# A change to a kernel

A Trainium2 kernel in Tile for eight cores. Each change is traced through the code before it is run; then its result is given, and at the end why.

## The inputs

From the reference program:

~~~python
kernel_name = 'mk_cond_resid_d4_seqx_r4_5e9815'
~~~

The reference program's inputs, by name, type and shape, before any split over the cores:

~~~text
x: bfloat16 [64, 64, 256]
cond_1024: bfloat16 [64, 256]
L0_cond_Wx: bfloat16 [256, 256]
L0_cond_Wh: bfloat16 [256, 256]
L0_cond_b: bfloat16 [256]
L1_cond_WQ_w: bfloat16 [256, 1024]
L1_cond_WQ_b: bfloat16 [1024]
L1_cond_WK_w: bfloat16 [256, 1024]
L1_cond_WK_b: bfloat16 [1024]
L1_cond_WV_w: bfloat16 [256, 1024]
L1_cond_WV_b: bfloat16 [1024]
L1_cond_WO_w: bfloat16 [1024, 256]
L1_cond_WO_b: bfloat16 [256]
L2_cond_Wx: bfloat16 [256, 1024]
L2_cond_Wh: bfloat16 [256, 1024]
L2_cond_b: bfloat16 [1024]
L3_cond_Wx: bfloat16 [256, 256]
L3_cond_Wh: bfloat16 [256, 256]
L3_cond_b: bfloat16 [256]
~~~

## The kernel

This version passes the check below. Parts that the changes do not touch are left out, as marked.

~~~python
import bisect
from concourse import mybir
from concourse.masks import make_identity
F = mybir.dt.float32
B = mybir.dt.bfloat16
AF = mybir.ActivationFunctionType
OP = mybir.AluOpType
AX = mybir.AxisListType
ET = mybir.EngineType
T = 64
NB = 8
ABLK = [(0, 4), (4, 8), (8, 16), (16, 32), (32, 48), (48, 64)]
OBLK = [(0, 16), (16, 32), (32, 48), (48, 56), (56, 60), (60, 62), (62, 63), (63, 64)]
S3 = [0, 4, 8, 16, 24, 32, 40, 48, 52, 56, 58, 60, 61, 62, 63, 64]
LAT = {("P", "A"): .178, ("P", "D"): .178, ("A", "P"): .175, ("A", "D"): .153, ("A", "A"): .2, ("A", "G"): .18,
       ("D", "P"): .15, ("D", "A"): .137, ("D", "D"): .132, ("D", "G"): .17, ("G", "P"): .2, ("G", "D"): .2,
       ("G", "A"): .2, ("G", "G"): .2, ("P", "P"): 0.0, ("P", "G"): .2}
class Plan:
    def __init__(self, nbank):
        self.busy = {e: [] for e in "PADG"}
        self.wr = {}
        self.rd = {}
        self.xb = {}
        self.banks = [[] for _ in range(nbank)]
        self.ops = []
        self.log = None
    def ready(self, key, t):
        self.wr[key] = (t, None)
    def when(self, eng, dur, r=(), w=(), x=None, after=0.0, pad=0.0):
        lat = lambda e: 0.0 if e is None else LAT[(e, eng)] + (pad if e != eng or eng in "AD" else 0.0)
        t = after
# ... lines 32 to 41 left out
        return self.fit(eng, t, dur, x)
    def op(self, eng, dur, fn, r=(), w=(), x=None, after=0.0, pad=0.0):
        t = self.when(eng, dur, r, w, x, after, pad)
        e = t + dur
        iv = self.busy[eng]
        bisect.insort(iv, (t, e))
        undo = [(iv, (t, e))]
        if x:
            lst = self.xb.setdefault(x, [])
            ent = (t, e, eng)
            bisect.insort(lst, ent)
            undo.append((lst, ent))
        sav = []
        for k in r:
            d = self.rd.setdefault(k, {})
            sav.append((d, eng, d.get(eng)))
            d[eng] = max(d.get(eng, 0.0), e)
        sw = []
        for k in w:
            sw.append((k, self.wr.get(k), self.rd.get(k)))
            self.wr[k] = (e, eng)
            self.rd[k] = {}
        rec = (t, len(self.ops), fn)
        self.ops.append(rec)
        if self.log is not None:
            self.log.append((undo, sav, sw))
        return t, e
    def fit(self, eng, t, dur, x):
        iv = self.busy[eng]
        while True:
# ... lines 72 to 92 left out
    def group(self, place):
        t = 0.0
        while True:
# ... lines 96 to 126 left out
            t = max(best, s + 0.05)
def tp(n, cols):
    return n * max(.0272, cols * .000834)
def ta(n, psum=True):
    return (.053 if psum else .095) + n * .000833
def td(n, fast=False):
    return .07 + n * (.00053 if fast else .00105)
def tg(n):
    return .09 + n * .0022
def input_shard_spec():
    s = ("core_a", "core_b", "hbm")
    return {"x": (s, None, None), "cond_1024": (s, None)}
def kernel(tc, ins, outs):
    nc = tc.nc
    pe, act, dve, pool, sp = nc.tensor, nc.scalar, nc.vector, nc.gpsimd, nc.sync
    out = outs[0]
    P = Plan(3)
    def mm(o, l, r, start=False):
        return pe.matmul(o, l, r, start=start, stop=True, skip_group_check=True)
    with (
        tc.tile_pool(name="cst", bufs=1) as cst,
        tc.psum_pool(name="pp", bufs=1) as pp,
    ):
        def sb(name, shape, dt):
            return cst.tile(shape, dt, name=name)
        every = [sb(f"every{b}", [128, 8, 256], B) for b in range(len(OBLK))]
        with tc.collective(replica_groups=[list(range(8))], shared_outs=[e[0:(b - a) * NB] for e, (a, b) in zip(every, OBLK)],
                           sems=len(OBLK)) as cc:
            b03 = sb("b03", [4, 128], B)
            brow = sb("brow", [34, 128], B)
            crow = sb("crow", [8, 256], B)
            warm = sb("warm", [128, 1], F)
            xr = sb("xr", [128, 4, 256], B)
            xv = ins["x"].rearrange("n (b t) d -> b t n d", b=4)
            def bload(eng, dst, nm):
                eng.dma_start(out=dst, in_=ins[nm].rearrange("(c p) -> c p", p=128))
            def xload(b):
                sp.dma_start(out=xr[:, b, :], in_=xv[b])
            def wload(eng, name, k, m):
                w = sb("w_" + name, [128, k, m], B)
                eng.dma_start(out=w[:], in_=ins[name].rearrange("(k p) m -> p k m", p=128))
                return w
            boff = {}
            o = 0
            for nm, n in [("L1_cond_WK_b", 8), ("L1_cond_WQ_b", 8), ("L1_cond_WV_b", 8), ("L1_cond_WO_b", 2), ("L2_cond_b", 8)]:
                boff[nm] = o
                o += n
            I = sb("I", [128, 128], B)
            E2 = sb("E2", [128, 2], B)
            Kb = sb("Kb", [128, 8, T + 2, NB], B)
            D0 = [sb(f"D0{i}", [128, 16, 2], F) for i in range(2)]
            D1 = [sb(f"D1{i}", [128, 16, 2], F) for i in range(2)]
            pbuf = [sb(f"pbuf{i}", [128, 128], B) for i in range(2)]
            maskf = sb("maskf", [128, 8], F)
            mt = sb("mt", [128, 16, 8], F)
            Sel = sb("Sel", [128, 24, 2, 64], B)
            avx = sb("avx", [128, 8 * 130], B)
            H0, H2, H3 = (sb(n, [128, 2, T, NB], B) for n in ("H0", "H2", "H3"))
            with tc.manual_schedule():
                dve.memset(warm[:], 0.0)
                make_identity(nc, I[:])
                W0x = wload(act, "L0_cond_Wx", 2, 256)
                W0h = wload(act, "L0_cond_Wh", 2, 256)
                bload(act, b03[2:4, :], "L3_cond_b")
                act.activation(warm[:], warm[:], AF.Sigmoid)
                xload(0)
                bload(sp, b03[0:2, :], "L0_cond_b")
                sp.dma_start(out=crow[:], in_=ins["cond_1024"][:, :])
                for nm, n in [("L1_cond_WK_b", 8), ("L1_cond_WQ_b", 8)]:
                    bload(sp, brow[boff[nm]:boff[nm] + n, :], nm)
                for nm, n in [("L1_cond_WV_b", 8), ("L1_cond_WO_b", 2), ("L2_cond_b", 8)]:
                    bload(act, brow[boff[nm]:boff[nm] + n, :], nm)
                WK = wload(sp, "L1_cond_WK_w", 2, 1024)
                WQ = wload(sp, "L1_cond_WQ_w", 2, 1024)
                WV = wload(sp, "L1_cond_WV_w", 2, 1024)
                WO = wload(sp, "L1_cond_WO_w", 8, 256)
                xload(1)
                W2x = wload(sp, "L2_cond_Wx", 2, 1024)
                W2h = wload(sp, "L2_cond_Wh", 2, 1024)
                xload(2)
                xload(3)
                W3x = wload(sp, "L3_cond_Wx", 2, 256)
                W3h = wload(sp, "L3_cond_Wh", 2, 256)
                for d in D0:
# ... lines 211 to 217 left out
                for q in pbuf:
                    dve.memset(q[:], 0.0)
                for h in (H0, H2, H3):
                    dve.memset(h[:], 0.0)
                pool.memset(mt[:], 0.0)
                pool.affine_select(out=mt[:], in_=mt[:], compare_op=OP.not_equal, fill=1.0, base=0,
                                   pattern=[[-8, 16], [-1, 8]], channel_multiplier=1)
                pool.memset(Sel[:], 0.0)
                pool.affine_select(out=Sel[:], in_=Sel[:], compare_op=OP.not_equal, fill=1.0, base=0,
                                   pattern=[[-2, 24], [-1, 2], [0, 64]], channel_multiplier=1)
                pool.memset(avx[:], 0.0)
            xT = sb("xT", [128, 2, T, NB], B)
            b03T = sb("b03T", [128, 4], B)
            bT = sb("bT", [128, 34], B)
            bF = sb("bF", [128, 34], F)
            cT = sb("cT", [128, 2, NB], B)
            X1, X2, X3, X4 = (sb(n, [128, 2, T, NB], B) for n in ("X1", "X2", "X3", "X4"))
            akx = sb("akx", [128, 8, NB, 2], B)
            Y = sb("Y", [128, 256], B)
            def two(name, shape, dt):
                return [sb(f"{name}{i}", shape, dt) for i in range(2)]
            Q_ = two("Q", [128, 8, 128], B)
            prod_ = two("prod", [128, 3, 8, 128], B)
            V_ = two("V", [128, 3, 8, 128], B)
            att_ = two("att", [128, 8, 128], B)
            SS_ = two("SS", [128, 4, 16], F)
# ... lines 244 to 249 left out
            pT_ = two("pT", [128, 128], B)
            pax_ = two("pax", [128, NB, 16], B)
            PA_ = two("PA", [128, 128], B)
            gf_ = two("gf", [128, 2, 8], F)
            go_ = two("go", [128, 2, 8], F)
            xo_ = [sb(f"xo{b}", [128, 256], B) for b in range(len(OBLK))]
            P03 = pp.tile([128, 4, 16 * NB], F, name="P03")
            GFO = pp.tile([128, 4, 16 * NB], F, name="GFO")
            GI = pp.tile([128, 2, 32 * NB], F, name="GI")
            GG = pp.tile([128, 2, 32 * NB], F, name="GG")
            CT = pp.tile([128, 2, 64], F, name="CT")
            AT = [pp.tile([128, 512], F, name=f"at{i}") for i in range(3)]
            for k, t in [("x0", 3.0), ("c", 3.6), ("b03", 4.2), ("W0x", 3.8), ("W0h", 4.5), ("b", 6.0), ("WK", 7.4), ("WQ", 8.8),
                         ("WV", 10.2), ("WO", 11.8), ("W2x", 13.6), ("W2h", 15.2), ("x1", 12.1), ("W3x", 16.2), ("W3h", 16.6),
                         ("x2", 15.5), ("x3", 15.7), ("I", 2.4), ("Sel", 9.2), ("mt", 3.2), ("avx", 10.2)]:
                P.ready(k, t)
            def bcast(t, off, n, w):
                return t[:, off:off + n].unsqueeze(2).broadcast_to([128, n, w])
            def at_group(steps, pad=.05):
                def place(t):
                    fill, s, e, last = [], None, 0.0, {}
                    for eng, dur, fn, r, w in steps:
                        aft = t
                        for en, x in last.items():
                            aft = max(aft, x + (LAT[(en, eng[0])] + pad if en == "P" and eng != "P" else 0.0))
                        if len(eng) > 1:
                            ends = [P.when(g, d, r, w, None, aft, pad) + d for g, d in zip(eng, dur)]
                            i = 0 if ends[0] <= ends[1] + .1 else 1
                            eng, dur, fn = eng[i], dur[i], fn[i]
                        a, b = P.op(eng, dur, (lambda fn=fn, fill=fill: fn(AT[fill[0]])), r, w, after=aft, pad=pad)
                        last[eng] = b
                        s = a if s is None else min(s, a)
                        e = max(e, b)
                    return s - .02, e + .2, fill
                P.group(place)
            def keys(nm, ts, *rest):
                return [(nm, t) + rest for t in ts]
            def xtrans(b):
                def f1(bk):
                    for c in range(2):
                        mm(bk[:, c * 128:(c + 1) * 128], xr[:, b, c * 128:(c + 1) * 128], I[:], start=(c == 0))
                def f2(bk):
                    dve.tensor_copy(xT[:, :, b * 16:(b + 1) * 16, :], bk[:, 0:256].rearrange("p (c t n) -> p c t n", c=2, n=NB))
                at_group([("P", .14, f1, [f"x{b}", "I"], []), ("D", td(256), f2, [], keys("xT", range(b * 16, b * 16 + 16)))])
            def rows_T(src, k, dst, key, dkey, nch=1):
                def f1(bk):
                    for c in range(nch):
                        mm(bk[:, c * k:(c + 1) * k], src[:, c * 128:(c + 1) * 128], I[0:k, 0:k], start=(c == 0))
                def f2(bk):
                    dve.tensor_copy(dst, bk[:, 0:nch * k])
                at_group([("P", .06, f1, [key, "I"], []), ("D", td(nch * k), f2, [], [dkey])])
            rows_T(crow, 8, cT[:].rearrange("p c n -> p (c n)"), "c", "cT", 2)
            xtrans(0)
            rows_T(b03, 4, b03T[:], "b03", "b03T")
            def ring(Pt, c0, nch, size, t0, t1):
                s = (t0 % size) * NB
                return Pt[:, c0:c0 + nch, s:s + (t1 - t0) * NB]
            def rkeys(R, ts):
                return [(R[4], t % R[2]) for t in ts]
            def reseed(R, bt, off, bk, t0, t1):
                Pt, c0, size, nch, nm = R
                P.op("D", td(nch * 8 * (t1 - t0)),
                     lambda: dve.tensor_copy(ring(Pt, c0, nch, size, t0, t1), bcast(bt, off, nch, (t1 - t0) * NB)),
                     [bk], rkeys(R, range(t0, t1)), x=nm[0], pad=.03)
            def proj(R, W, wk_, col, X, xk, t0, t1, coff=0):
                Pt, c0, size, _, nm = R
                def f():
                    for m in range(2):
                        for k in range(2):
                            mm(ring(Pt, c0 + coff + m, 1, size, t0, t1), W[:, k, col + m * 128:col + (m + 1) * 128], X[:, k, t0:t1, :])
                P.op("P", tp(4, (t1 - t0) * 8), f, [wk_] + keys(xk, range(t0, t1)), rkeys(R, range(t0, t1)), x=nm[0], pad=.03)
            def rec(R, W, wk_, col, Hs, hk, t, end, coff=0, sub=None, pad=0.0):
                Pt, c0, size, _, nm = R
                te = t + 1 if t == 0 else min(t + 4, end)
                def f():
                    for m in range(2):
                        for k in range(2):
                            mm(ring(Pt, c0 + coff + m, 1, size, t, te), W[:, k, col + m * 128:col + (m + 1) * 128],
                               cT[:, k, :] if t == 0 else Hs[:, k, t - 1:te - 1, :])
                P.op("P", tp(4, 8), f, [wk_, "cT" if t == 0 else (hk, t - 1)] + [(nm, u % size) for u in range(t, te)],
                     [(nm, t % size, coff)], x=nm[0], pad=pad)
            R0 = (P03, 0, 16, 2, ("P03", 0))
            R3 = (P03, 2, 16, 2, ("P03", 2))
            RF = (GFO, 0, 16, 4, ("GFO", 0))
            RI = (GI, 0, 32, 2, ("GI", 0))
            RG = (GG, 0, 32, 2, ("GG", 0))
            def seed(Pt, bt, off, n, w, bk, ws, x):
                P.op("P", .23, lambda: mm(Pt[:], I[:], bcast(bt, off, n, w), start=True), [bk, "I"], ws, x=x)
            l0n = [0]
            def l0_until(t):
                while l0n[0] <= min(t, T - 1):
                    s = l0n[0]
                    if s == 0:
                        seed(P03, b03T, 0, 4, 128, "b03T", rkeys(R0, range(16)) + rkeys(R3, range(16)), "P03")
                    if s % 8 == 0:
                        if s >= 16:
                            reseed(R0, b03T, 0, "b03T", s, s + 8)
                        proj(R0, W0x, "W0x", 0, xT, "xT", s, s + 8)
                    rec(R0, W0h, "W0h", 0, H0, "H0", s, s // 8 * 8 + 8)
                    P.op("A", ta(16), lambda s=s: act.activation(H0[:, :, s, :], ring(P03, 0, 2, 16, s, s + 1), AF.Tanh),
                         [(("P03", 0), s % 16, 0)], [("H0", s), (("P03", 0), s % 16)], x="P03")
                    l0n[0] += 1
            def cond_proj(W, wk_, nm, readers):
                def f(bk):
                    mm(bk[:, 0:64], I[:], bcast(bT, boff[nm], 8, NB), start=True)
                    for c in range(8):
                        for k in range(2):
                            mm(bk[:, c * 8:c * 8 + 8], W[:, k, c * 128:(c + 1) * 128], cT[:, k, :])
                at_group([("P", tp(17, 8), f, [wk_, "bT", "cT", "I"], [])] + readers)
            def a_setup_k():
                cond_proj(WK, "WK", "L1_cond_WK_b", [
                    ("D", td(128), lambda bk: dve.tensor_tensor(
                        akx[:].rearrange("p c n g -> p (c n) g"), bk[:, 0:64].unsqueeze(2).broadcast_to([128, 64, 2]),
                        E2[:].unsqueeze(1).broadcast_to([128, 64, 2]), OP.mult), [], ["akx"])])
            def a_setup_v():
                def cp(bk, g):
                    q = slice(g * 64, (g + 1) * 64)
                    dst = avx[q, :].rearrange("p (c x) -> p c x", x=130)[:, :, 0:128].rearrange("p c (n h) -> p c n h", h=16)[:, :, :, g]
                    act.activation(dst, bk[q, 0:64].rearrange("p (c n) -> p c n", n=NB), AF.Copy)
                cond_proj(WV, "WV", "L1_cond_WV_b", [
                    ("A", ta(64), lambda bk, g=g: cp(bk, g), [], ["avx"]) for g in range(2)])
                at_group([("P", tp(1, 256), lambda bk, c=c: mm(bk[:, 0:256], avx[:, c * 128:(c + 1) * 128], WO[:, c, :], start=(c == 0)),
                           ["avx", "WO"], []) for c in range(8)] + [
                          ("A", ta(256), lambda bk: act.activation(Y[:], bk[:, 0:256], AF.Copy), [], ["Y"])])
            def attn_block(b):
                t0, t1 = ABLK[b]
                nt = t1 - t0
                CB = nt * NB
                R = slice(0, CB)
                z = b % 2
                k0 = 0 if b == 0 else t0 + 1
                k1 = min(t1 + 1, T)
                kw = (k1 - k0) * NB
                cg = 32 // nt
                early = b < 3
                slack = -.2 if early else .6
                Q, prod, V, att, p = Q_[z], prod_[z], V_[z], att_[z], pbuf[z]
                SS, sm, mx, sd, e1, e2, su = (q[z][R] for q in (SS_, sm_, mx_, sd_, e1_, e2_, su_))
                pT, pax, PA = pT_[z], pax_[z][R], PA_[z]
                mk = maskf[R].unsqueeze(2).broadcast_to([CB, NB, 16])
                def tn(ap):
                    return ap.rearrange("p c (t n) -> p c t n", n=NB)
                def vec(n, fast, f, r, w, pd=.04):
                    dD, dG = td(n, fast), tg(n)
                    eD = P.when("D", dD, r, w, None, 0.0, pd) + dD
                    eG = P.when("G", dG, r, w, None, 0.0, pd) + dG
                    if eG <= eD + slack:
                        P.op("G", dG, lambda: f(pool), r, w, pad=pd)
                    else:
                        P.op("D", dD, lambda: f(dve), r, w, pad=pd)
                vec(2 * kw, True, lambda e: e.tensor_tensor(X1[:, :, k0:k1, :], xT[:, :, k0:k1, :], H0[:, :, k0:k1, :], OP.add),
                    keys("xT", range(k0, k1)) + keys("H0", range(k0, k1)), keys("X1", range(k0, k1)))
                for c0 in range(0, 8, cg):
                    cs = range(c0, c0 + cg)
                    sl = slice(c0, c0 + cg)
                    for isk in (True, False):
# ... lines 406 to 409 left out
                        if early:
                            def f0(bk, bo=bo, wd=wd, c0=c0):
                                mm(bk[:, 0:cg * wd], I[:], bcast(bT, boff[bo] + c0, cg, wd), start=True)
                            steps = [("P", tp(1, cg * wd), f0, xk if b else xk[:3], [])]
# ... lines 414 to 416 left out
                            def f1(bk, i=i, c=c, W=W, ta_=ta_, tb_=tb_, wd=wd):
                                for k in range(2):
                                    mm(bk[:, i * wd:(i + 1) * wd], W[:, k, c * 128:(c + 1) * 128], X1[:, k, ta_:tb_, :],
                                       start=(not early and i == 0 and k == 0))
                            steps.append(("P", tp(2, wd), f1, xk, []))
                        if early:
                            def f2(bk, isk=isk, ta_=ta_, tb_=tb_, wd=wd, sl=sl):
                                dst = Kb[:, sl, ta_ + 1:tb_ + 1, :] if isk else tn(Q[:, sl, R])
                                act.activation(dst, bk[:, 0:cg * wd].rearrange("p (c t n) -> p c t n", c=cg, n=NB), AF.Copy)
                            def f3(bk, isk=isk, ta_=ta_, tb_=tb_, wd=wd, sl=sl):
                                dst = Kb[:, sl, ta_ + 1:tb_ + 1, :] if isk else tn(Q[:, sl, R])
                                dve.tensor_copy(dst, bk[:, 0:cg * wd].rearrange("p (c t n) -> p c t n", c=cg, n=NB))
                            steps.append(("AD", (ta(cg * wd), td(cg * wd)), (f2, f3), [], sum(wks, [])))
                        else:
                            for i, c in enumerate(cs):
                                def f2(bk, i=i, c=c, isk=isk, ta_=ta_, tb_=tb_, wd=wd, bo=bo):
                                    dst = Kb[:, c, ta_ + 1:tb_ + 1, :] if isk else Q[:, c, R].rearrange("p (t n) -> p t n", n=NB)
                                    act.activation(dst, bk[:, i * wd:(i + 1) * wd].rearrange("p (t n) -> p t n", n=NB), AF.Identity,
                                                   bias=bF[:, boff[bo] + c:boff[bo] + c + 1])
                                def f3(bk, i=i, c=c, isk=isk, ta_=ta_, tb_=tb_, wd=wd, bo=bo):
                                    dst = Kb[:, c, ta_ + 1:tb_ + 1, :] if isk else Q[:, c, R].rearrange("p (t n) -> p t n", n=NB)
                                    dve.tensor_scalar(dst, bk[:, i * wd:(i + 1) * wd].rearrange("p (t n) -> p t n", n=NB),
                                                      bF[:, boff[bo] + c:boff[bo] + c + 1], None, OP.add)
                                steps.append(("AD", (ta(wd) + .095, td(wd)), (f2, f3), ["bF"], wks[i]))
                        at_group(steps)
                    for j in range(3):
                        vec(cg * CB, True, lambda e, j=j, sl=sl: e.tensor_tensor(
                            tn(prod[:, j, sl, R]), tn(Q[:, sl, R]), Kb[:, sl, t0 + j:t1 + j, :], OP.mult),
                            [("Q", z, c) for c in cs] + [("K", c, t) for c in cs for t in range(t0 + j - 1, t1 + j - 1)],
                            [("prod", z, j, c) for c in cs])
                if b == 0:
                    a_setup_k()
                def fs(bk, j, cs):
                    Sj = bk[R, 0:48].rearrange("p (j h) -> p j h", j=3)
                    Sa = bk[R, 64:192].rearrange("p (n h) -> p n h", n=NB)
                    for c in cs:
                        if j == 3:
                            mm(Sa[:, :, 2 * c:2 * c + 2], Q[:, c, R], akx[:, c, :, :], start=(c == 0))
                        else:
                            mm(Sj[:, j, 2 * c:2 * c + 2], prod[:, j, c, R], E2[:])
                allp = [("prod", z, j, c) for j in range(3) for c in range(8)]
                steps = [("P", tp(4, 8), lambda bk, j=j, c0=c0: fs(bk, j, range(c0, c0 + 4)),
                          ["akx"] + [("Q", z, c) for c in range(8)] + ([] if early else allp)
                          if j == 3 else [("prod", z, j, c) for c in range(c0, c0 + 4)], [])
                         for j in (3, 0, 1, 2) for c0 in (0, 4)]
                steps += [("D", td(128), lambda bk: dve.tensor_tensor(sm, bk[R, 64:192].rearrange("p (n h) -> p n h", n=NB), mk, OP.mult),
                           ["maskf"], [("sm", z)]),
                          ("A", ta(48), lambda bk: act.activation(SS[:, 0:3, :], bk[R, 0:48].rearrange("p (j h) -> p j h", j=3), AF.Copy),
                           [], [("SS", z)])]
                at_group(steps)
                def D(n, f, r, w):
                    P.op("D", td(n), f, [(k, z) for k in r], [(k, z) for k in w], pad=.03)
                D(128, lambda: dve.tensor_reduce(SS[:, 3, :], sm.rearrange("p n h -> p h n"), AX.X, OP.add), ["sm"], ["SS3"])
                D(64, lambda: dve.tensor_reduce(mx, SS.rearrange("p j h -> p h j"), AX.X, OP.max), ["SS", "SS3"], ["mx"])
                D(64, lambda: dve.tensor_tensor(sd, SS, mx.unsqueeze(1).broadcast_to([CB, 4, 16]), OP.subtract), ["SS", "SS3", "mx"], ["sd"])
                P.op("A", ta(64, False), lambda: act.activation(e2, sd, AF.Sigmoid, scale=-1.0), [("sd", z)], [("e2", z)], pad=.03)
                P.op("D", .48, lambda: dve.reciprocal(e1, e2), [("e2", z)], [("e1", z)], pad=.03)
                D(64, lambda: dve.tensor_reduce(su, e1.rearrange("p j h -> p h j"), AX.X, OP.add), ["e1"], ["su"])
# ... lines 475 to 479 left out
                          ("D", td(CB), lambda bk: dve.tensor_copy(pT[:, R], bk[0:128, R]), [], [("pT", z)])])
# ... lines 481 to 484 left out
                        def f1(bk, j=j, cs=cs):
                            for i, c in enumerate(cs):
                                mm(bk[:, i * CB:(i + 1) * CB], Sel[:, j * 8 + c, :, :].rearrange("p g d -> p (g d)"), pT[:, R], start=(i == 0))
                        def f2(bk, j=j, sl=sl):
                            dve.tensor_tensor(tn(V[:, j, sl, R]), bk[:, 0:cg * CB].rearrange("p (c t n) -> p c t n", c=cg, n=NB),
                                              Kb[:, sl, t0 + j:t1 + j, :], OP.mult)
# ... lines 491 to 504 left out
                def fo(bk, c):
                    for m in range(2):
                        mm(bk[:, m * CB:(m + 1) * CB], WO[:, c, m * 128:(m + 1) * 128], att[:, c, R], start=(c == 0 and m == 0))
                def fo2(bk):
                    for m in range(2):
                        mm(bk[:, m * CB:(m + 1) * CB], Y[:, m * 128:(m + 1) * 128], PA[:, R])
                if nt == 4:
                    def fov(bk, j, cs):
                        for c in cs:
                            for m in range(2):
                                mm(bk[:, m * CB:(m + 1) * CB], WO[:, c, m * 128:(m + 1) * 128], V[:, j, c, R], start=(j == 0 and c == 0 and m == 0))
                    steps = [("P", tp(8, CB), lambda bk, j=j, c0=c0: fov(bk, j, range(c0, c0 + 4)),
                              ["WO"] + [("V", z, j, c) for c in range(c0, c0 + 4)], []) for j in range(3) for c0 in (0, 4)]
                else:
                    aw = [("att", z, c) for c in range(8)]
                    steps = [("P", tp(2, CB), lambda bk, c=c: fo(bk, c), ["WO", ("PA", z)] + aw, []) for c in range(8)]
                steps += [("P", tp(2, CB), fo2, ["Y", ("PA", z)], [])]
                for m in range(2):
                    def fx(bk, m=m):
                        dve.scalar_tensor_tensor(X2[:, m, t0:t1, :], bk[:, m * CB:(m + 1) * CB].rearrange("p (t n) -> p t n", n=NB),
                                                 bF[:, boff["L1_cond_WO_b"] + m:boff["L1_cond_WO_b"] + m + 1], X1[:, m, t0:t1, :], OP.add, OP.add)
                    steps += [("D", td(CB), fx, ["bF"] + keys("X1", range(t0, t1)), keys("X2" if m else "X2a", range(t0, t1)))]
                at_group(steps)
            BL2 = boff["L2_cond_b"]
            def l2_unit(t0, t1):
                if t0 == 0:
                    seed(GFO, bT, BL2 + 2, 4, 128, "bT", rkeys(RF, range(16)), "GFO")
                    seed(GI, bT, BL2 + 0, 2, 256, "bT", rkeys(RI, range(32)), "GI")
                    seed(GG, bT, BL2 + 6, 2, 256, "bT", rkeys(RG, range(32)), "GG")
                if t0 >= 16:
                    reseed(RF, bT, BL2 + 2, "bT", t0, t1)
                if t0 >= 32:
                    reseed(RI, bT, BL2 + 0, "bT", t0, t1)
                    reseed(RG, bT, BL2 + 6, "bT", t0, t1)
                proj(RF, W2x, "W2x", 256, X2, "X2", t0, t1)
                proj(RI, W2x, "W2x", 0, X2, "X2", t0, t1)
                proj(RG, W2x, "W2x", 768, X2, "X2", t0, t1)
                proj(RF, W2x, "W2x", 512, X2, "X2", t0, t1, coff=2)
            def un(ap):
                return ap.rearrange("p (c n) -> p c n", c=2)
            def l2_step(t):
                z = t % 2
                D, E, gf, go = D0[z], D1[z], gf_[z], go_[z]
                c_new = CT[:, z, 0:32].rearrange("p (u s) -> p u s", s=2)
                c_old = CT[:, 1 - z, 0:32].rearrange("p (u s) -> p u s", s=2)
                tcn = CT[:, z, 32:48]
                def gate(R, col, coff, fn, w):
                    nm = R[4]
                    rec(R, W2h, "W2h", col, H2, "H2", t, 4 if t < 4 else t // 8 * 8 + 8, coff=coff)
                    P.op("A", ta(16), fn, [(nm, t % R[2], coff)], w + [(nm, t % R[2], "x", coff)], x=nm[0])
                    for k in ([(nm, t % R[2])] if not (R is RF and coff == 0) else []):
                        P.rd.setdefault(k, {})["A"] = max(P.rd.get(k, {}).get("A", 0.0), P.wr[(nm, t % R[2], "x", coff)][0])
                gate(RF, 256, 0, lambda: act.activation(gf[:], ring(GFO, 0, 2, 16, t, t + 1), AF.Sigmoid), [("gf", z)])
                if t > 0:
                    P.op("D", td(16), lambda: dve.tensor_tensor(E[:, :, 1], gf[:].rearrange("p c n -> p (c n)"), c_old[:, :, 1], OP.mult),
                         [("gf", z), ("c", 1 - z)], [("fc", z)])
                gate(RI, 0, 0, lambda: act.activation(un(D[:, :, 1]), ring(GI, 0, 2, 32, t, t + 1), AF.Sigmoid), [("gi", z)])
                gate(RG, 768, 0, lambda: act.activation(un(E[:, :, 0]), ring(GG, 0, 2, 32, t, t + 1), AF.Tanh), [("gg", z)])
                gate(RF, 512, 2, lambda: act.activation(go[:], ring(GFO, 2, 2, 16, t, t + 1), AF.Sigmoid), [("go", z)])
                aft = P.wr[("fc", z)][0] + .206 if t > 0 else 0.0
                P.op("D", .116, lambda: dve.tensor_tensor_scan(CT[:, z, 0:32], D[:].rearrange("p u s -> p (u s)"),
                                                             E[:].rearrange("p u s -> p (u s)"), 0.0, OP.mult, OP.add),
                     [("gi", z), ("gg", z), ("fc", z)], [("c", z)], after=aft)
                P.op("A", ta(16), lambda: act.activation(tcn, c_new[:, :, 1], AF.Tanh), [("c", z)], [("tc", z)])
                return P.op("D", td(16), lambda: dve.tensor_tensor(H2[:, :, t, :], go[:], un(tcn), OP.mult),
                            [("go", z), ("tc", z)], [("H2", t)])[0]
            def l3_proj(t0, t1):
                late = t1 > 52
                n = 16 * (t1 - t0)
                P.op("D" if late else "G", td(n, True) if late else tg(n),
                     lambda: (dve if late else pool).tensor_tensor(X3[:, :, t0:t1, :], X2[:, :, t0:t1, :], H2[:, :, t0:t1, :], OP.add),
                     keys("X2", range(t0, t1)) + keys("H2", range(t0, t1)), keys("X3", range(t0, t1)), pad=.03)
                if t0 >= 16:
                    reseed(R3, b03T, 2, "b03T", t0, t1)
                proj(R3, W3x, "W3x", 0, X3, "X3", t0, t1)
            def l3_step(t):
                rec(R3, W3h, "W3h", 0, H3, "H3", t, min(q for q in S3 if q > t), pad=.03)
                P.op("A", ta(16), lambda: act.activation(H3[:, :, t, :], ring(P03, 2, 2, 16, t, t + 1), AF.Tanh),
                     [(("P03", 2), t % 16, 0)], [("H3", t), (("P03", 2), t % 16)], x="P03", pad=.03)
            def out_block(b):
                t0, t1 = OBLK[b]
                ts = range(t0, t1)
                n = (t1 - t0) * NB
                late = t1 > 56
                xo = xo_[b]
                P.op("D" if late else "G", td(2 * n, True) if late else tg(2 * n),
                     lambda: (dve if late else pool).tensor_tensor(X4[:, :, t0:t1, :], X3[:, :, t0:t1, :], H3[:, :, t0:t1, :], OP.add),
                     keys("X3", ts) + keys("H3", ts), keys("X4", ts), pad=.03)
                def f1(bk):
                    for c in range(2):
                        mm(bk[0:n, c * 128:(c + 1) * 128], X4[:, c, t0:t1, :].rearrange("p t n -> p (t n)"), I[:], start=(c == 0))
                at_group([("P", .14, f1, keys("X4", ts) + ["I"], []),
                          ("D", td(256), lambda bk: dve.tensor_copy(xo[0:n], bk[0:n, 0:256]), [], [("xo", b)])], pad=.03)
                P.op("G", .3, lambda: cc.remote_dma_broadcast_einops(every[b][0:n], xo[0:n], remote_sem=cc.sems[b], repeat="R p f -> S p R f"),
                     [("xo", b)], [], pad=.05)
            l0_until(4)
            rows_T(brow, 34, bT[:], "b", "bT")
            P.op("D", td(34, True), lambda: dve.tensor_copy(bF[:], bT[:]), ["bT"], ["bF"])
            P.op("D", .16, lambda: dve.tensor_reduce(maskf[:], mt[:].rearrange("p t n -> p n t"), AX.X, OP.max), ["mt"], ["maskf"])
            xdone = [1]
            s3i = 0
            ob = 0
            for b, (t0, t1) in enumerate(ABLK):
                if b > 0:
                    ahead = ABLK[min(b + 1, len(ABLK) - 1)][1]
                    for xb in range(xdone[0], min(ahead // 16 + 1, 4)):
                        xtrans(xb)
                    xdone[0] = max(xdone[0], min(ahead // 16 + 1, 4))
                    l0_until(ahead)
                attn_block(b)
                if b == 0:
                    l0_until(ABLK[1][1])
                for u in range(t0, t1, 8):
                    l2_unit(u, min(u + 8, t1))
                    for t in range(u, min(u + 8, t1)):
                        l2_step(t)
                nb = ABLK[b - 1][1] if b > 0 else 0
                lim = nb if b < len(ABLK) - 1 else T
                while s3i < len(S3) - 1 and S3[s3i + 1] <= lim:
                    l3_proj(S3[s3i], S3[s3i + 1])
# ... lines 625 to 635 left out
            for b, (a, e) in enumerate(OBLK):
                R = slice(0, (e - a) * NB)
# ... lines 638 to 645 left out
~~~

## The check

Each version is built for the chip and then run in the instruction-level simulator with its race detector on. The run must end, and the outputs must be finite and agree with the reference within bounds. A version can fail by a data race, a semaphore race, a deadlock, NaN or inf, wrong values, a read of memory that it has not written, or a refusal by the build. The simulator fills memory that was never written with NaN and refuses most reads of bytes that still belong to an earlier tile. Tile gives a tile its slot at its first write; tiles of one tag take their slots in the order in which the code first writes them, while other ready work may be reordered; a deadlock over slots is found when the kernel is built. The race detector takes semaphore waits and drains, with what follows from them, as order. Queue order serves between TensorE's matmuls and transposes, except in the row-tile case below; on another engine it does not order a compute instruction's write after an earlier compute instruction's read, whatever the distance. It also counts as data races, when nothing orders them, two engines on one PSUM bank and 32-partition quadrant, reads included; two matmuls from different row tiles of one tiling mode into one bank and quadrant; and two Pool instructions in which different Q7 cores both read or both write the same 16 partitions, the cores being counted from each operand's start partition. A wait on an engine's compute instruction covers its earlier compute instructions. Most reads of SBUF or PSUM bytes last written under another tensor's name are refused, padding included.

## Change 1, to the kernel above

~~~diff
--- before.py
+++ after.py
@@ -9,7 +9,7 @@
 ET = mybir.EngineType
 T = 64
 NB = 8
-ABLK = [(0, 4), (4, 8), (8, 16), (16, 32), (32, 48), (48, 64)]
+ABLK = [(0, 8), (8, 16), (16, 32), (32, 48), (48, 64)]
 OBLK = [(0, 16), (16, 32), (32, 48), (48, 56), (56, 60), (60, 62), (62, 63), (63, 64)]
 S3 = [0, 4, 8, 16, 24, 32, 40, 48, 52, 56, 58, 60, 61, 62, 63, 64]
 LAT = {("P", "A"): .178, ("P", "D"): .178, ("A", "P"): .175, ("A", "D"): .153, ("A", "A"): .2, ("A", "G"): .18,
@@ -140,7 +140,7 @@
     nc = tc.nc
     pe, act, dve, pool, sp = nc.tensor, nc.scalar, nc.vector, nc.gpsimd, nc.sync
     out = outs[0]
-    P = Plan(3)
+    P = Plan(4)
     def mm(o, l, r, start=False):
         return pe.matmul(o, l, r, start=start, stop=True, skip_group_check=True)
     with (
@@ -152,8 +152,8 @@
         every = [sb(f"every{b}", [128, 8, 256], B) for b in range(len(OBLK))]
         with tc.collective(replica_groups=[list(range(8))], shared_outs=[e[0:(b - a) * NB] for e, (a, b) in zip(every, OBLK)],
                            sems=len(OBLK)) as cc:
-            b03 = sb("b03", [4, 128], B)
-            brow = sb("brow", [34, 128], B)
+            b0 = sb("b0", [2, 128], B)
+            brow = sb("brow", [36, 128], B)
             crow = sb("crow", [8, 256], B)
             warm = sb("warm", [128, 1], F)
             xr = sb("xr", [128, 4, 256], B)
@@ -168,11 +168,11 @@
                 return w
             boff = {}
             o = 0
-            for nm, n in [("L1_cond_WK_b", 8), ("L1_cond_WQ_b", 8), ("L1_cond_WV_b", 8), ("L1_cond_WO_b", 2), ("L2_cond_b", 8)]:
+            for nm, n in [("L1_cond_WK_b", 8), ("L1_cond_WQ_b", 8), ("L1_cond_WV_b", 8), ("L1_cond_WO_b", 2), ("L2_cond_b", 8), ("L3_cond_b", 2)]:
                 boff[nm] = o
                 o += n
             I = sb("I", [128, 128], B)
-            E2 = sb("E2", [128, 2], B)
+            E2 = sb("E2", [128, 32], B)
             Kb = sb("Kb", [128, 8, T + 2, NB], B)
             D0 = [sb(f"D0{i}", [128, 16, 2], F) for i in range(2)]
             D1 = [sb(f"D1{i}", [128, 16, 2], F) for i in range(2)]
@@ -187,15 +187,14 @@
                 make_identity(nc, I[:])
                 W0x = wload(act, "L0_cond_Wx", 2, 256)
                 W0h = wload(act, "L0_cond_Wh", 2, 256)
-                bload(act, b03[2:4, :], "L3_cond_b")
+                bload(act, brow[boff["L3_cond_b"]:boff["L3_cond_b"] + 2, :], "L3_cond_b")
                 act.activation(warm[:], warm[:], AF.Sigmoid)
                 xload(0)
-                bload(sp, b03[0:2, :], "L0_cond_b")
                 sp.dma_start(out=crow[:], in_=ins["cond_1024"][:, :])
-                for nm, n in [("L1_cond_WK_b", 8), ("L1_cond_WQ_b", 8)]:
-                    bload(sp, brow[boff[nm]:boff[nm] + n, :], nm)
-                for nm, n in [("L1_cond_WV_b", 8), ("L1_cond_WO_b", 2), ("L2_cond_b", 8)]:
-                    bload(act, brow[boff[nm]:boff[nm] + n, :], nm)
+                bload(sp, b0[:], "L0_cond_b")
+                for nm, n, eng in [("L1_cond_WK_b", 8, sp), ("L1_cond_WQ_b", 8, sp), ("L1_cond_WO_b", 2, pool), ("L2_cond_b", 8, pool),
+                                   ("L1_cond_WV_b", 8, pool)]:
+                    bload(eng, brow[boff[nm]:boff[nm] + n, :], nm)
                 WK = wload(sp, "L1_cond_WK_w", 2, 1024)
                 WQ = wload(sp, "L1_cond_WQ_w", 2, 1024)
                 WV = wload(sp, "L1_cond_WV_w", 2, 1024)
@@ -227,9 +226,9 @@
                                    pattern=[[-2, 24], [-1, 2], [0, 64]], channel_multiplier=1)
                 pool.memset(avx[:], 0.0)
             xT = sb("xT", [128, 2, T, NB], B)
-            b03T = sb("b03T", [128, 4], B)
-            bT = sb("bT", [128, 34], B)
-            bF = sb("bF", [128, 34], F)
+            b0T = sb("b0T", [128, 2], B)
+            bT = sb("bT", [128, 36], B)
+            bF = sb("bF", [128, 36], F)
             cT = sb("cT", [128, 2, NB], B)
             X1, X2, X3, X4 = (sb(n, [128, 2, T, NB], B) for n in ("X1", "X2", "X3", "X4"))
             akx = sb("akx", [128, 8, NB, 2], B)
@@ -253,15 +252,14 @@
             gf_ = two("gf", [128, 2, 8], F)
             go_ = two("go", [128, 2, 8], F)
             xo_ = [sb(f"xo{b}", [128, 256], B) for b in range(len(OBLK))]
-            P03 = pp.tile([128, 4, 16 * NB], F, name="P03")
+            BA = pp.tile([128, 4, 16 * NB], F, name="BA")
+            BB = pp.tile([128, 4, 16 * NB], F, name="BB")
             GFO = pp.tile([128, 4, 16 * NB], F, name="GFO")
-            GI = pp.tile([128, 2, 32 * NB], F, name="GI")
-            GG = pp.tile([128, 2, 32 * NB], F, name="GG")
             CT = pp.tile([128, 2, 64], F, name="CT")
-            AT = [pp.tile([128, 512], F, name=f"at{i}") for i in range(3)]
-            for k, t in [("x0", 3.0), ("c", 3.6), ("b03", 4.2), ("W0x", 3.8), ("W0h", 4.5), ("b", 6.0), ("WK", 7.4), ("WQ", 8.8),
-                         ("WV", 10.2), ("WO", 11.8), ("W2x", 13.6), ("W2h", 15.2), ("x1", 12.1), ("W3x", 16.2), ("W3h", 16.6),
-                         ("x2", 15.5), ("x3", 15.7), ("I", 2.4), ("Sel", 9.2), ("mt", 3.2), ("avx", 10.2)]:
+            AT = [pp.tile([128, 512], F, name=f"at{i}") for i in range(4)]
+            for k, t in [("x0", 2.7), ("c", 3.4), ("b0", 4.2), ("W0x", 3.4), ("W0h", 4.1), ("b", 5.4), ("WK", 7.4), ("WQ", 9.0),
+                         ("WV", 10.5), ("WO", 12.1), ("x1", 12.3), ("W2x", 13.9), ("W2h", 15.5), ("x2", 15.7), ("x3", 15.9), ("W3x", 16.3),
+                         ("W3h", 16.7), ("I", 1.9), ("Sel", 9.7), ("mt", 4.2), ("avx", 10.7)]:
                 P.ready(k, t)
             def bcast(t, off, n, w):
                 return t[:, off:off + n].unsqueeze(2).broadcast_to([128, n, w])
@@ -300,7 +298,7 @@
                 at_group([("P", .06, f1, [key, "I"], []), ("D", td(nch * k), f2, [], [dkey])])
             rows_T(crow, 8, cT[:].rearrange("p c n -> p (c n)"), "c", "cT", 2)
             xtrans(0)
-            rows_T(b03, 4, b03T[:], "b03", "b03T")
+            rows_T(b0, 2, b0T[:], "b0", "b0T")
             def ring(Pt, c0, nch, size, t0, t1):
                 s = (t0 % size) * NB
                 return Pt[:, c0:c0 + nch, s:s + (t1 - t0) * NB]
@@ -328,26 +326,28 @@
                                cT[:, k, :] if t == 0 else Hs[:, k, t - 1:te - 1, :])
                 P.op("P", tp(4, 8), f, [wk_, "cT" if t == 0 else (hk, t - 1)] + [(nm, u % size) for u in range(t, te)],
                      [(nm, t % size, coff)], x=nm[0], pad=pad)
-            R0 = (P03, 0, 16, 2, ("P03", 0))
-            R3 = (P03, 2, 16, 2, ("P03", 2))
+            R0 = (BA, 0, 16, 2, ("BA", 0))
+            R3 = (BB, 0, 16, 2, ("BB", 0))
             RF = (GFO, 0, 16, 4, ("GFO", 0))
-            RI = (GI, 0, 32, 2, ("GI", 0))
-            RG = (GG, 0, 32, 2, ("GG", 0))
-            def seed(Pt, bt, off, n, w, bk, ws, x):
-                P.op("P", .23, lambda: mm(Pt[:], I[:], bcast(bt, off, n, w), start=True), [bk, "I"], ws, x=x)
+            RI = (BA, 2, 16, 2, ("BA", 2))
+            RG = (BB, 2, 16, 2, ("BB", 2))
+            def seed(R, bt, off, bk, start):
+                Pt, c0, size, n, nm = R
+                P.op("P", tp(1, n * 128), lambda: mm(Pt[:, c0:c0 + n, :], I[:], bcast(bt, off, n, 128), start=start),
+                     [bk, "I"] + ([] if start else [nm[0]]), rkeys(R, range(16)) + ([nm[0]] if start else []), x=nm[0])
             l0n = [0]
             def l0_until(t):
                 while l0n[0] <= min(t, T - 1):
                     s = l0n[0]
                     if s == 0:
-                        seed(P03, b03T, 0, 4, 128, "b03T", rkeys(R0, range(16)) + rkeys(R3, range(16)), "P03")
+                        seed(R0, b0T, 0, "b0T", True)
                     if s % 8 == 0:
                         if s >= 16:
-                            reseed(R0, b03T, 0, "b03T", s, s + 8)
+                            reseed(R0, b0T, 0, "b0T", s, s + 8)
                         proj(R0, W0x, "W0x", 0, xT, "xT", s, s + 8)
                     rec(R0, W0h, "W0h", 0, H0, "H0", s, s // 8 * 8 + 8)
-                    P.op("A", ta(16), lambda s=s: act.activation(H0[:, :, s, :], ring(P03, 0, 2, 16, s, s + 1), AF.Tanh),
-                         [(("P03", 0), s % 16, 0)], [("H0", s), (("P03", 0), s % 16)], x="P03")
+                    P.op("A", ta(16), lambda s=s: act.activation(H0[:, :, s, :], ring(BA, 0, 2, 16, s, s + 1), AF.Tanh),
+                         [(("BA", 0), s % 16, 0)], [("H0", s), (("BA", 0), s % 16)], x="BA")
                     l0n[0] += 1
             def cond_proj(W, wk_, nm, readers):
                 def f(bk):
@@ -360,7 +360,7 @@
                 cond_proj(WK, "WK", "L1_cond_WK_b", [
                     ("D", td(128), lambda bk: dve.tensor_tensor(
                         akx[:].rearrange("p c n g -> p (c n) g"), bk[:, 0:64].unsqueeze(2).broadcast_to([128, 64, 2]),
-                        E2[:].unsqueeze(1).broadcast_to([128, 64, 2]), OP.mult), [], ["akx"])])
+                        E2[:, 0:2].unsqueeze(1).broadcast_to([128, 64, 2]), OP.mult), [], ["akx"])])
             def a_setup_v():
                 def cp(bk, g):
                     q = slice(g * 64, (g + 1) * 64)
@@ -381,7 +381,7 @@
                 k1 = min(t1 + 1, T)
                 kw = (k1 - k0) * NB
                 cg = 32 // nt
-                early = b < 3
+                early = b < 2
                 slack = -.2 if early else .6
                 Q, prod, V, att, p = Q_[z], prod_[z], V_[z], att_[z], pbuf[z]
                 SS, sm, mx, sd, e1, e2, su = (q[z][R] for q in (SS_, sm_, mx_, sd_, e1_, e2_, su_))
@@ -447,19 +447,18 @@
                 if b == 0:
                     a_setup_k()
                 def fs(bk, j, cs):
-                    Sj = bk[R, 0:48].rearrange("p (j h) -> p j h", j=3)
-                    Sa = bk[R, 64:192].rearrange("p (n h) -> p n h", n=NB)
+                    Sa = bk[R, 128:256].rearrange("p (n h) -> p n h", n=NB)
                     for c in cs:
                         if j == 3:
                             mm(Sa[:, :, 2 * c:2 * c + 2], Q[:, c, R], akx[:, c, :, :], start=(c == 0))
                         else:
-                            mm(Sj[:, j, 2 * c:2 * c + 2], prod[:, j, c, R], E2[:])
+                            mm(bk[R, 16 * j + 2 * c:16 * j + 2 * c + 32], prod[:, j, c, R], E2[:])
                 allp = [("prod", z, j, c) for j in range(3) for c in range(8)]
                 steps = [("P", tp(4, 8), lambda bk, j=j, c0=c0: fs(bk, j, range(c0, c0 + 4)),
                           ["akx"] + [("Q", z, c) for c in range(8)] + ([] if early else allp)
                           if j == 3 else [("prod", z, j, c) for c in range(c0, c0 + 4)], [])
                          for j in (3, 0, 1, 2) for c0 in (0, 4)]
-                steps += [("D", td(128), lambda bk: dve.tensor_tensor(sm, bk[R, 64:192].rearrange("p (n h) -> p n h", n=NB), mk, OP.mult),
+                steps += [("D", td(128), lambda bk: dve.tensor_tensor(sm, bk[R, 128:256].rearrange("p (n h) -> p n h", n=NB), mk, OP.mult),
                            ["maskf"], [("sm", z)]),
                           ("A", ta(48), lambda bk: act.activation(SS[:, 0:3, :], bk[R, 0:48].rearrange("p (j h) -> p j h", j=3), AF.Copy),
                            [], [("SS", z)])]
@@ -528,12 +527,12 @@
             BL2 = boff["L2_cond_b"]
             def l2_unit(t0, t1):
                 if t0 == 0:
-                    seed(GFO, bT, BL2 + 2, 4, 128, "bT", rkeys(RF, range(16)), "GFO")
-                    seed(GI, bT, BL2 + 0, 2, 256, "bT", rkeys(RI, range(32)), "GI")
-                    seed(GG, bT, BL2 + 6, 2, 256, "bT", rkeys(RG, range(32)), "GG")
+                    seed(R3, bT, boff["L3_cond_b"], "bT", True)
+                    seed(RF, bT, BL2 + 2, "bT", True)
+                    seed(RI, bT, BL2 + 0, "bT", False)
+                    seed(RG, bT, BL2 + 6, "bT", False)
                 if t0 >= 16:
                     reseed(RF, bT, BL2 + 2, "bT", t0, t1)
-                if t0 >= 32:
                     reseed(RI, bT, BL2 + 0, "bT", t0, t1)
                     reseed(RG, bT, BL2 + 6, "bT", t0, t1)
                 proj(RF, W2x, "W2x", 256, X2, "X2", t0, t1)
@@ -550,7 +549,7 @@
                 tcn = CT[:, z, 32:48]
                 def gate(R, col, coff, fn, w):
                     nm = R[4]
-                    rec(R, W2h, "W2h", col, H2, "H2", t, 4 if t < 4 else t // 8 * 8 + 8, coff=coff)
+                    rec(R, W2h, "W2h", col, H2, "H2", t, t // 8 * 8 + 8, coff=coff)
                     P.op("A", ta(16), fn, [(nm, t % R[2], coff)], w + [(nm, t % R[2], "x", coff)], x=nm[0])
                     for k in ([(nm, t % R[2])] if not (R is RF and coff == 0) else []):
                         P.rd.setdefault(k, {})["A"] = max(P.rd.get(k, {}).get("A", 0.0), P.wr[(nm, t % R[2], "x", coff)][0])
@@ -558,8 +557,8 @@
                 if t > 0:
                     P.op("D", td(16), lambda: dve.tensor_tensor(E[:, :, 1], gf[:].rearrange("p c n -> p (c n)"), c_old[:, :, 1], OP.mult),
                          [("gf", z), ("c", 1 - z)], [("fc", z)])
-                gate(RI, 0, 0, lambda: act.activation(un(D[:, :, 1]), ring(GI, 0, 2, 32, t, t + 1), AF.Sigmoid), [("gi", z)])
-                gate(RG, 768, 0, lambda: act.activation(un(E[:, :, 0]), ring(GG, 0, 2, 32, t, t + 1), AF.Tanh), [("gg", z)])
+                gate(RI, 0, 0, lambda: act.activation(un(D[:, :, 1]), ring(BA, 2, 2, 16, t, t + 1), AF.Sigmoid), [("gi", z)])
+                gate(RG, 768, 0, lambda: act.activation(un(E[:, :, 0]), ring(BB, 2, 2, 16, t, t + 1), AF.Tanh), [("gg", z)])
                 gate(RF, 512, 2, lambda: act.activation(go[:], ring(GFO, 2, 2, 16, t, t + 1), AF.Sigmoid), [("go", z)])
                 aft = P.wr[("fc", z)][0] + .206 if t > 0 else 0.0
                 P.op("D", .116, lambda: dve.tensor_tensor_scan(CT[:, z, 0:32], D[:].rearrange("p u s -> p (u s)"),
@@ -575,12 +574,12 @@
                      lambda: (dve if late else pool).tensor_tensor(X3[:, :, t0:t1, :], X2[:, :, t0:t1, :], H2[:, :, t0:t1, :], OP.add),
                      keys("X2", range(t0, t1)) + keys("H2", range(t0, t1)), keys("X3", range(t0, t1)), pad=.03)
                 if t0 >= 16:
-                    reseed(R3, b03T, 2, "b03T", t0, t1)
+                    reseed(R3, bT, boff["L3_cond_b"], "bT", t0, t1)
                 proj(R3, W3x, "W3x", 0, X3, "X3", t0, t1)
             def l3_step(t):
                 rec(R3, W3h, "W3h", 0, H3, "H3", t, min(q for q in S3 if q > t), pad=.03)
-                P.op("A", ta(16), lambda: act.activation(H3[:, :, t, :], ring(P03, 2, 2, 16, t, t + 1), AF.Tanh),
-                     [(("P03", 2), t % 16, 0)], [("H3", t), (("P03", 2), t % 16)], x="P03", pad=.03)
+                P.op("A", ta(16), lambda: act.activation(H3[:, :, t, :], ring(BB, 0, 2, 16, t, t + 1), AF.Tanh),
+                     [(("BB", 0), t % 16, 0)], [("H3", t), (("BB", 0), t % 16)], x="BB", pad=.03)
             def out_block(b):
                 t0, t1 = OBLK[b]
                 ts = range(t0, t1)
@@ -597,9 +596,9 @@
                           ("D", td(256), lambda bk: dve.tensor_copy(xo[0:n], bk[0:n, 0:256]), [], [("xo", b)])], pad=.03)
                 P.op("G", .3, lambda: cc.remote_dma_broadcast_einops(every[b][0:n], xo[0:n], remote_sem=cc.sems[b], repeat="R p f -> S p R f"),
                      [("xo", b)], [], pad=.05)
-            l0_until(4)
-            rows_T(brow, 34, bT[:], "b", "bT")
-            P.op("D", td(34, True), lambda: dve.tensor_copy(bF[:], bT[:]), ["bT"], ["bF"])
+            l0_until(ABLK[0][1])
+            rows_T(brow, 36, bT[:], "b", "bT")
+            P.op("D", td(36, True), lambda: dve.tensor_copy(bF[:], bT[:]), ["bT"], ["bF"])
             P.op("D", .16, lambda: dve.tensor_reduce(maskf[:], mt[:].rearrange("p t n -> p n t"), AX.X, OP.max), ["mt"], ["maskf"])
             xdone = [1]
             s3i = 0
@@ -613,6 +612,8 @@
                     l0_until(ahead)
                 attn_block(b)
                 if b == 0:
+                    xtrans(1)
+                    xdone[0] = 2
                     l0_until(ABLK[1][1])
                 for u in range(t0, t1, 8):
                     l2_unit(u, min(u + 8, t1))
~~~

### Trace

1. The hunks in order.
- `ABLK` drops `(0, 4), (4, 8)` for `(0, 8)`, leaving five blocks.
- `Plan(4)` gives the planner a fourth scratch bank.
- `b03` becomes `b0` [2,128]. `brow` becomes [36,128], with the L3 bias in rows 34-35.
- `E2` widens from 2 to 32 columns.
- Bias loads change order, and three move to the `pool` queue.
- `b0T`, `bT` and `bF` are resized.
- PSUM `P03`, `GI`, `GG` and three `AT` become `BA`, `BB` and four `AT`. Ready times change.
- The rings become `R0`/`RI` in `BA` and `R3`/`RG` in `BB`. `seed` takes a ring and a `start` flag.
- `akx` uses `E2[:, 0:2]`, `early` becomes `b < 2`, and the score matmuls write 32 columns.
- `l2_unit`, `gate`, `l3_proj`, `l3_step` and the main loop follow.

2. Blocks. For b=0, `nt`=8, `CB`=64, `cg`=4, `k0`=0, `k1`=9, `kw`=72. X1 needs xT and H0 for t=0..8. Does the state exist by then? `l0_until(ABLK[0][1])` runs s=0..8 inclusive, and `xtrans(0)` gives xT 0..15. At s=8 `proj` reads xT 8..15. The K group writes 4*72=288 columns and Q writes 256, both inside 512. The supply covers the demand.

3. Next trips. After b=0, `xtrans(1)` is planned before `l0_until(16)`, whose s=16 trip projects xT 16..23, which `xtrans(1)` writes. At b=1, `ahead`=32 and `range(2, min(3, 4))` gives `xtrans(2)`, then `l0_until(32)` at s=32 projects 32..39 from that block. At b=2, `ahead`=48, `xtrans(3)` runs, and s=48 reads block 3. At b=3 and b=4, `ahead`=64 and L0 stops at 63. Block 1 needs X1 9..16, which are present. Every xT read has its writer earlier in the plan.

4. The `nt == 4` branch is now never taken; nt=8 uses the `att` branch with `fo`, which the old block (8,16) used. Parts of that path (lines 475-504, the call of `a_setup_v` among them) are left out, so no claim is made about them. `pbuf[z]` was zeroed whole, and rows 0..63 are enough for CB=64.

5. PSUM space. `BA`, `BB` and `GFO` are 4*128*4 = 2048 B each; `CT` takes one bank; four `AT` take 2048 B each. That is 3+1+4 = 8 banks, which is exactly the number that exists. `AT[fill[0]]` has indices 0..3, matching `Plan(4)`.

6. Shared banks and accumulate bits. Could the `start` seed of one ring wipe its neighbour's bits? The Trainium skill's PSUM page says that a first matmul clears bits over the whole 2 KiB bank in the written quadrants, and that later matmuls without it overwrite where the bit is clear and add where it is set. In `BA`, `seed(R0, ..., True)` comes at s=0 and covers columns 0..255. `seed(RI, ..., False)` reads key `"BA"`, which the first seed writes, so it is planned after it. It finds bits 256..511 clear, overwrites with bias and sets them. No other matmul in `BA` has `start=True`: `proj` and `rec` call `mm` with the default. In `BB`, `seed(R3, ..., True)` is planned first, and `RG`'s seed reads `"BB"`. TensorE writes land in issue order, so the clear precedes each non-start seed. The idiom is the permitted one with disjoint columns.

7. Rings of 16 for RI and RG. Slots 0..15 are seeded, and from t0=16 `reseed(RI ...)` copies bias over slots 0..7. Could it overtake the gate reads of t=0..7? Each `gate` reads `(nm, t % R[2], coff)` and then stores the reader's time in `P.rd[(nm, t % R[2])]["A"]` for RI and RG; `rec` records a P read of the same slots. `reseed` writes `rkeys`, the same names, and `l2_unit(16, 24)` is called after steps 0..15. The body of `when` is partly left out, but the write keys are the same mechanism the 32-slot ring used at t0=32. At t0=24 slots 8..15 follow alike; the last unit, 56..63, uses slots 8..15. The vector write leaves the bits set, so `proj` adds to the bias.

8. `rec` with `t // 8 * 8 + 8`. At t=1, `te`=5: slots 1..4 get W*H2[0..3], of which H2[1..3] are still the memset zeros. Slot 4 used to be unprojected then; now unit (0,8) projects 0..7 beforehand. Is H2[1] possibly written before this read? H2[1] needs `go` and `tc`, hence all four gates of t=1. So zeros are added. t=7 ends at 8, and t=57 ends at 61. Slots never cross an aligned eight, so the ring slice does not wrap.

9. Two engines on one bank: `BA` now has L0's tanh and RI's sigmoid on ScalarE, the reseeds on VectorE and TensorE writes. Collisions need unsynchronised access, but every access is to the one tile `BA`, and Tile's bank tracker orders any same-bank pair of two engines within a tensor. Each `op` here also passes `x=nm[0]`, `"BA"` or `"BB"`. No free pair remains.

10. Wide score matmuls. `bk[R, 16 * j + 2 * c:16 * j + 2 * c + 32]` runs from 0..31 (j=0, c=0) through 30..61 (j=1, c=7) to 46..77 (j=2, c=7), so below 128 where `Sa` now begins. The j=3, c=0 matmul has `start` and is the first step; `aft` keeps P steps in order. At j=0, c=0, columns 0..31 are overwritten: 0,1 with sums, the others with 0. c=1 adds its sums at 2,3 and zeros to 4..31, and overwrites 32,33 with 0. j=1, c=0 adds at 16,17. Every later product adds zero outside its own two columns, so 0..47 hold the old values. The operands [128,CB] and [128,32] agree in shape.

11. That relies on `E2` columns 2..31 being zero. The lines that initialise `E2` are not printed (211-217 are left out, and the diff does not alter them). A whole-tile zero with two columns written after it fits the new width, but no printed line closes it. This stays the principal uncertainty. `akx` takes `E2[:, 0:2]`, matching its [128,64,2] shape.

12. Biases. Offsets: WK 0, WQ 8, WV 16, WO 24, L2 26, L3 34. The loads cover rows 0..35 of `brow`, so `rows_T(brow, 36, ...)` reads nothing unwritten. `b0` rows 0..1 are loaded by `sp`, and `b0T` feeds `R0` with two columns. L3 takes `bT` 34..35. The moved loads on `pool` write SBUF from DRAM with the same tensors and tile dtype as before, so no new cast. Completion is a semaphore that Tile inserts; the ready times only steer the plan.

13. L3: at b=1, `nb`=8, so `S3` chunks (0,4) and (4,8) run with H2 0..7 done. `R3` was seeded in `l2_unit(0, 8)`, planned earlier. b=2 takes up to 16, b=3 up to 32, and b=4 has `lim`=64. `R3` reseeds from 16 with `bT` at 34. No printed line still names `P03`, `GI`, `GG` or `b03`.

14. Weighing: no certain fault is found. The riskiest new access is the shared-bank seed of `RI` and `RG` without `start`, closed by `[bk, "I"] + ([] if start else [nm[0]])`. The residual risk is the unseen fill of `E2`. The forecast is that the version passes.

Verdict before the run: it passes the check (chance of passing: 82 in 100).

### Result

The version passed the check.

## Why change 1 passed

A near version read memory that it had not written, or went out of bounds:

~~~text
concourse.bass_interp.WorkerFailure: Worker process crashed during simulation: 1 (exit code 1), 2 (exit code 1), 3 (exit code 1), 4 (exit code 1), 5 (exit code 1), 6 (exit code 1), 7 (exit code 1), 8 (exit code 1)
Worker 1 raised RuntimeError: Attempt to read data for sbuf tensor xT_195 (id: 45) accessed memory that's uninitialized
(The other workers' errors are in this exception's `raised`, and on stderr.)
~~~

From that version to this one (the hunks that bear on the fault; 13 others are left out):

~~~diff
--- before.py
+++ after.py
@@ -615,4 +613,6 @@
                 attn_block(b)
                 if b == 0:
+                    xtrans(1)
+                    xdone[0] = 2
                     l0_until(ABLK[1][1])
                 for u in range(t0, t1, 8):
~~~

The easiest place to break was the transposed input `xT` when the first block grew to eight steps. `ABLK[1][1]` is now 16, where the starting kernel had 8. After block 0, `l0_until(ABLK[1][1])` therefore runs s=16, and `s % 8 == 0` makes `proj(R0, W0x, "W0x", 0, xT, "xT", s, s + 8)` read steps 16..23. `xtrans(0)` writes only 0..15, since it fills `b * 16:(b + 1) * 16`.

Two added lines, `xtrans(1)` and `xdone[0] = 2`, put the writer of 16..31 in the plan before that read and stop the loop from repeating it at b=1.

The near version lacks those two lines, so there `xtrans(1)` comes only at b=1. Its message names tensor `xT_195` as read while uninitialized. The message names no instruction; with those two lines taken out of the code above, the s=16 projection is the only printed read of `xT` that is planned before its writer. With 8 as the second bound, the starting kernel stopped at s=8, which reads 8..15, and `xtrans(1)` came before the next `l0_until`.

The deciding rule is the check's: no read of memory that was never written. The order follows from the code.

On a chip. No chip run of this version is shown, and a pass in the simulator leaves that open.

The trace in hindsight. Step 3 decided it: `xtrans(1)` planned before the s=16 projection of 16..23, with the later trips counted correctly.

Step 10 has one false line: "Every later product adds zero outside its own two columns". The j=0, c=2 product covers 4..35, while the earlier ones reached 33, so it overwrites 34 and 35 with zero because their bits are clear. Columns 0..47 still end with the right sums.

Step 11 rested on left-out lines 211-217. The result settles that doubt for this run: the wide `E2` is filled so that the scores come out within bounds. Step 4 left 475-504 unclaimed, and step 7 leaned on the partly hidden `when`; the pass shows no fault from either.

To carry over. When block bounds change in a kernel that runs a recurrence ahead to the next block's end, recompute the furthest input step the look-ahead projects, and check that the transposes planned before it have written that far.
